# A change to a kernel

A Trainium2 kernel in raw Bass. Each change is traced through the code before it is run; then its result is given, and at the end why.

## The inputs

From the reference program:

~~~python
kernel_name = 'mk_dlrm_tower_d1_rec_r8_e8f7d6'
~~~

The reference program's inputs, by name, type and shape:

~~~text
dense_ctx: float32 [2048, 16]
ids: int32 [2048, 26]
tbl_0: float32 [1250, 32]
tbl_1: float32 [125000, 32]
tbl_2: float32 [1000, 32]
tbl_3: float32 [1250, 32]
tbl_4: float32 [1250, 32]
tbl_5: float32 [12500, 32]
tbl_6: float32 [12500, 32]
tbl_7: float32 [1250, 32]
tbl_8: float32 [125000, 32]
tbl_9: float32 [1250, 32]
tbl_10: float32 [1000, 32]
tbl_11: float32 [1250, 32]
tbl_12: float32 [12500, 32]
tbl_13: float32 [125000, 32]
tbl_14: float32 [1250, 32]
tbl_15: float32 [12500, 32]
tbl_16: float32 [1250, 32]
tbl_17: float32 [1250, 32]
tbl_18: float32 [125000, 32]
tbl_19: float32 [125000, 32]
tbl_20: float32 [1250, 32]
tbl_21: float32 [12500, 32]
tbl_22: float32 [12500, 32]
tbl_23: float32 [1250, 32]
tbl_24: float32 [1250, 32]
tbl_25: float32 [1250, 32]
W_top1: float32 [272, 512]
b_top1: float32 [512]
W_top2: float32 [512, 256]
b_top2: float32 [256]
W_top3: float32 [256, 1]
L0_rec_W1: float32 [128, 26, 26]
L0_rec_b1: float32 [128]
L0_rec_W2: float32 [128, 128, 26]
L0_rec_b2: float32 [128]
~~~

## The kernel

This version passes the check below. Parts that the changes do not touch are left out, as marked.

~~~python
from contextlib import ExitStack
import concourse.bass as bass
from concourse import mybir
P = 128
BATCH, FIELDS, DIM = 2048, 26, 32
TILES = BATCH // P
QUADS = P // DIM
DENSE, HID1, HID2 = 16, 512, 256
M1, M2 = HID1 // P, HID2 // P
HOT = [20, 23, 24, 25, 2, 10]
ORDER = [f for f in range(FIELDS) if f not in HOT] + HOT
HOTS = len(HOT)
COLD = FIELDS - HOTS
HOT_P, HOT_CHUNKS = 125, 10
HOT_CHUNKS_OF = [10, 10, 10, 10, 8, 8]
ROUNDS = [range(0, 3), range(3, 6)]
PARTS = 3
FIRST_HOT = 0
STACK = [(0, 0, 0), (DENSE, 1, 0), (2 * DENSE, 2, 0), (64, 0, 1), (64 + DENSE, 1, 1), (96, 0, 2)]
STACK_ROWS = 96 + DENSE
HALF = FIELDS // 2
K0, L0, U0, V0 = 0, 4, 8, 9
GROUP_OF = [(K0, L0), (L0, U0), (U0, V0), (V0, HALF)]
BLOCK = 32
WITHIN = sum((b - a) * (b - a + 1) // 2 for a, b in GROUP_OF)
KL, KLU = (L0 - K0) * (U0 - L0), U0 - K0
KEPT = KL + KLU
ACROSS = HALF * (HALF + 1) // 2 - WITHIN
ONE_AT, X_AT = WITHIN, BLOCK
NONE_AT = BLOCK + ACROSS
E_AT = 3 * BLOCK
ROWS = [E_AT + HALF, E_AT]
BASE = [0, ROWS[0]]
PAIRS = ROWS[0] + ROWS[1]
COLS = FIELDS + 1
C_ONE, C_B = HALF, HALF + 1
AT_HALF = [0, C_B]
S_0, S_1, S_OWN = 0, HALF + 1, 2 * (HALF + 1)
OWN_SLOTS = 3
OWN_BLOCKS = 2 * OWN_SLOTS
OWN_FIRST = OWN_BLOCKS - (HALF - U0)
S_E = S_OWN + OWN_SLOTS
NSLOT = S_E + HALF
SLOT_ONE = [S_0, S_1 + HALF]
N_PIECES = 2 * HALF + OWN_SLOTS
TERMS_W = [(b - a) * (HALF - (b - a)) for a, b in GROUP_OF]
TERMS_X = [(U0 - L0) * (HALF - U0) + HALF - V0, (L0 - K0) * (HALF - U0) + HALF - V0, KLU * (HALF - V0), 0]
TERMS = [w + x for w, x in zip(TERMS_W, TERMS_X)]
SPEC = [TERMS[0], TERMS[1], TERMS[2] + KEPT, TERMS[3] + KEPT]
AT_OWN = E_AT
AT_FH = AT_OWN + WITHIN
COMMON = AT_FH + HALF * HALF
WPACK = [[SPEC[g] + COMMON + SPEC[g + 1] for g in (0, 2)] for n in range(2)]
WPACK_AT = [[0, WPACK[0][0]], [sum(WPACK[0]), sum(WPACK[0]) + WPACK[1][0]]]
WPACK_ALL = sum(WPACK[0]) + sum(WPACK[1])
HR = DIM // 2
GR = 8
GROUPS = DIM // GR
GPH = GROUPS // 2
RW = 512 // 4
GX = [P, 2 + 2 * HALF, HALF]
GX_AT = [0, E_AT, E_AT]
GX_FIRST = [0, GX[0], GX[0] + GX[1]]
Z1_ROWS = [E_AT + GX[2], E_AT + GX[1]]
RING = 5
YS = 4
CROSS = [(0, (L0, U0), (K0, L0)), (KL, (U0, V0), (K0, U0)), (KEPT, (V0, HALF), (K0, V0))]
def group(q):
    return [g for g, (a, b) in enumerate(GROUP_OF) if a <= q < b][0]
def bank_columns(n, g):
    return (SPEC[g], 0) if g % 2 == 0 else (0, COMMON)
def within_row(q):
    row = 0
    for a, b in GROUP_OF:
        if q < b:
            return row + (q - a) * (q - a + 1) // 2, a
        row += (b - a) * (b - a + 1) // 2
def others(g):
    a, b = GROUP_OF[g]
    return [r for r in ((0, a, 0), (b, HALF, a)) if r[0] < r[1]]
def wait(engine, sem, count):
    if count > 0:
        engine.wait_ge(sem, count)
def build(nc, ap, tables, out):
    f32, bf16, f16, i32 = mybir.dt.float32, mybir.dt.bfloat16, mybir.dt.float16, mybir.dt.int32
    ALU, ACT = mybir.AluOpType, mybir.ActivationFunctionType
    ctx = ExitStack()
    with ctx:
        def sb(name, shape, dt=f32):
            return ctx.enter_context(nc.sbuf_tensor(name, shape, dt))
        def pb(name, shape):
            return ctx.enter_context(nc.psum_tensor(name, shape, f32))
        def sem(name):
            return ctx.enter_context(nc.semaphore(name))
# ... lines 95 to 100 left out
        cw = sb("cw", [P, N_PIECES, P])
        wz1 = sb("wz1", [P, 3, P])
        late = sb("late", [P, 2 * HID1 + M1 * HID2 + M1 * P + M2 * P + 2 * P + 2 * P])
        wt1 = late[:, 0:2 * HID1].rearrange("p (k m) -> p k m", k=2)
        at = 2 * HID1
        wt2 = late[:, at:at + M1 * HID2].rearrange("p (k m) -> p k m", k=M1)
# ... lines 107 to 123 left out
        one_hot = sb("one_hot", [P, HOT_CHUNKS, HOTS, P], bf16)
# ... lines 125 to 128 left out
        ids_b = [sb(f"ids_b{p}", [HOT_P, HOTS, P + 2], f16) for p in range(2)]
# ... lines 130 to 138 left out
        HOT_F = HOTS * HOT_CHUNKS * DIM
        hot_n = tt0_mem[0:HOT_P, WPACK_ALL:WPACK_ALL + HOT_F].rearrange("p (j c d) -> p j c d", j=HOTS, d=DIM)
        at = WPACK_ALL + HOT_F
        dense_flat = tt0_mem[:, at:at + TILES * DENSE]
        dense_n = dense_flat.rearrange("p (t f) -> p t f", f=DENSE)
        at += TILES * DENSE
        dense_part = [tt0_mem[:, at:at + TILES * DENSE].bitcast(bf16)[:, i * TILES * DENSE:(i + 1) * TILES * DENSE]
                      .rearrange("p (t f) -> p t f", f=DENSE) for i in range(2)]
        at += TILES * DENSE
        wz1_t = tt0_mem[:, at:at + 3 * P].rearrange("p (i h) -> p i h", h=P)
        assert at + 3 * P <= NSLOT * P
        wd = prod[0][:, :, :].rearrange("p r c -> p (r c)")[0:STACK_ROWS, 0:HID1]
        dense_s = prod[1][:, :, :].rearrange("p r c -> p (r c)")[:, 0:TILES * STACK_ROWS].rearrange(
            "p (t f) -> p t f", f=STACK_ROWS)
        H3, STRIPE, STRIPE_UV = HALF ** 3, max(TERMS), max(TERMS[2:])
        fold_mem = tt[1][:, :, :].rearrange("p s b -> p (s b)")
        fold_half = fold_mem[:, 0:2 * H3].rearrange("p (n x y d) -> p n x y d", n=2, x=HALF, y=HALF)
        fold_kl = fold_mem[:, 2 * H3:2 * H3 + 2 * U0 * STRIPE].rearrange("p (n x c) -> p n x c", n=2, x=U0)
        assert 2 * H3 + 2 * U0 * STRIPE <= NSLOT * P
        cb_own_turned = uv_mem[:, 0:OWN_SLOTS * P]
        fold_uv = uv_mem[:, :].rearrange("p (n x c) -> p n x c", n=2, x=HALF - U0)
        def fold_own(x0, x1, c0, c1):
            if x0 < U0:
                return fold_kl[:, :, x0:x1, c0:c1]
            return fold_uv[:, :, x0 - U0:x1 - U0, c0:c1]
        ids_d = nc.dram_tensor("hot_ids_16", (TILES, HOTS * P), f16, kind="Internal").ap()
        ps_t = [pb(f"ps_t{n}", [P, 1024]) for n in range(2)]
        ps_z = pb("ps_z", [P, 512])
        ps_1 = pb("ps_1", [P, 512])
        ps_e = pb("ps_e", [P, 512])
        ps_s = pb("ps_s", [P, 512])
        z1_ps, z2_ps = ps_z[:, 0:P], ps_z[:, P:2 * P]
        ps_2 = ps_1[:, 0:M2 * P]
        y_ps = ps_1[0:1, M2 * P:(M2 + 1) * P]
        e_ps = ps_e[:, 0:HR * COLS].rearrange("p (r s) -> p r s", s=COLS)
        last1_ps = [ps_t[m // 2][:, (m % 2) * 512:(m % 2) * 512 + P] for m in range(M1)]
        last2_ps = [ps_1[:, 0:P], ps_e[:, 0:P]]
        last_y_ps = ps_s[0:1, 0:P]
        dense_bank = [ps_z, ps_1, ps_e, ps_s]
        base_bank = [ps_z[:, :], ps_1[:, :], ps_e[:, :], ps_s[:, :], ps_t[0][:, 0:512], ps_t[0][:, 512:],
                     ps_t[1][:, 0:512], ps_t[1][:, 512:]]
        cw_bank = [ps_z, ps_1, ps_t[1][:, 512:]]
        s_idx, s_pack, s_w2, s_dense = sem("s_idx"), sem("s_pack"), [sem("s_w2a"), sem("s_w2b")], sem("s_dense")
        s_wz, s_hot, s_ids, s_wd, s_top = sem("s_wz"), sem("s_hot"), sem("s_ids"), sem("s_wd"), sem("s_top")
        s_small = sem("s_small")
        s_ident0, s_ident, s_rows = sem("s_ident0"), sem("s_ident"), sem("s_rows")
        s_parts = sem("s_parts")
        s_ids_d = sem("s_ids_d")
# ... lines 187 to 193 left out
        s_base_ps, s_base_ev = sem("s_base_ps"), sem("s_base_ev")
        s_fold = sem("s_fold")
        s_own_turned = sem("s_own_turned")
        s_cw_ps, s_cw_ev = sem("s_cw_ps"), sem("s_cw_ev")
        s_hot_parts = sem("s_hot_parts")
        s_wparts = sem("s_wparts")
        s_b2 = sem("s_b2")
        ids_ready = [sem(f"ids_ready{p}") for p in range(2)]
        gather_done = [[sem(f"gather_done{b}{n}") for n in range(2)] for b in range(RING)]
        et_done = sem("et_done")
        one_hot_ready = [sem(f"one_hot_ready{i}") for i in range(2)]
        rows_picked = [sem(f"rows_picked{i}") for i in range(2)]
        rows_placed = [sem(f"rows_placed{i}") for i in range(2)]
        bd_ready = sem("bd_ready")
        e_mirrored, e_read = sem("e_mirrored"), sem("e_read")
        prod_ready = [sem(f"prod_ready{h}") for h in range(2)]
        t_done = [sem(f"t_done{n}") for n in range(2)]
        t_copied = [sem(f"t_copied{n}") for n in range(2)]
        gx_ready = [sem(f"gx_ready{p}") for p in range(2)]
        z_done = sem("z_done")
# ... lines 214 to 220 left out
        MOVED = 16 * (HALF + 1)
        DENSE_TURNS = [range(t, t + 4) for t in range(0, TILES, 4)]
        pieces = [(cb_all[:, n, d, :], (S_0 + 1, S_1)[n] + d) for n in range(2) for d in range(HALF)]
        pieces += [(cb_own_turned[:, i * P:(i + 1) * P], S_OWN + i) for i in range(OWN_SLOTS)]
        CW_TURNS = [range(c, min(c + 4, N_PIECES)) for c in range(0, N_PIECES, 4)]
        LAST = TILES - 1
        def hot_count(t):
            return t - FIRST_HOT + 1
        def gathers_of(t, n):
            whole = HALF if n == 0 else HALF
            cold = HALF if n == 0 else HALF - HOTS
            return sum(whole if u < FIRST_HOT else cold for u in range(t % RING, t + 1, RING))
        block = ctx.enter_context(nc.Block())
        @block.sync
        def _(sp):
            sp.dma_start(idx_all[:, :, :], ap["idx"]).then_inc(s_idx, 16)
            sp.dma_start(ids_i[:, :], ap["hot_ids"]).then_inc(s_ids, 16)
            sp.dma_start(wpack_all, ap["wa"]).then_inc(s_pack, 16)
            sp.dma_start(wpack_t, ap["wb"]).then_inc(s_pack, 16)
            w2_half = [slice(i * HALF, (i + 1) * HALF) for i in range(2)]
            sp.dma_start(w2t[:, w2_half[0], :], ap["w2t"][:, w2_half[0], :]).then_inc(s_w2[0], 16)
            sp.dma_start(wd, ap["wd"]).then_inc(s_wd, 16)
            sp.dma_start(hot_n, ap["hot"]).then_inc(s_hot, 16)
            sp.dma_start(w2t[:, w2_half[1], :], ap["w2t"][:, w2_half[1], :]).then_inc(s_w2[1], 16)
            sp.dma_start(wz1[:, :, :], ap["za"]).then_inc(s_wz, 16)
            sp.dma_start(wz1_t, ap["zb"]).then_inc(s_wz, 16)
            sp.dma_start(small[:, :], ap["small"]).then_inc(s_small, 16)
            def spread_ids(t):
                for i in range(2):
                    wait(sp, one_hot_ready[i], hot_count(t - 2))
                sp.dma_start(ids_b[t % 2][:, :, 0:P], ids_d[t:t + 1, :].rearrange("a (j s) -> a j s", s=P)
                             .partition_broadcast(HOT_P).rearrange("p a j s -> p (a j) s")
                             ).then_inc(ids_ready[t % 2], 16)
            def move_gx(t):
                p, k = t % 2, t // 2
                sp.wait_ge(t_copied[0], GROUPS * (t + 1))
                wait(sp, z_done, t - 1)
                places = [gx[p], tt[p][:, SLOT_ONE[1], :], tt[p][:, SLOT_ONE[0], :]]
                for i, place in enumerate(places):
                    row, end = GX_FIRST[i], GX_FIRST[i] + GX[i]
                    while row < end:
                        d, a = row // HALF, row % HALF
                        count, at = min(HALF - a, end - row), GX_AT[i] + row - GX_FIRST[i]
                        sp.dma_start(place[at:at + count, :],
                                     tt[p][E_AT + a:E_AT + a + count, S_E + d, :]).then_inc(gx_ready[p], 16)
                        row += count
            def store_y(t):
                sp.wait_ge(y_ready, t + 1)
                sp.dma_start(out[t * P:(t + 1) * P, :].rearrange("b a -> a b"), y[:, t % YS, :]).then_inc(s_out[t % YS], 16)
            sp.wait_ge(s_hot_parts, 1)
            sp.dma_start(ids_d, ids_h[:, :]).then_inc(s_ids_d, 16)
            sp.wait_ge(s_ids_d, 16)
            spread_ids(0)
            spread_ids(1)
            sp.wait_ge(s_cw_ps, len(CW_TURNS))
            sp.dma_start(wt1[:, :, :], ap["wt1"]).then_inc(s_top, 16)
            sp.dma_start(wt2[:, :, :], ap["wt2"]).then_inc(s_top, 16)
            spread_ids(2)
            for t in range(TILES):
                if t + 3 < TILES:
                    spread_ids(t + 3)
                move_gx(t)
                if t >= 3:
                    store_y(t - 3)
            for t in range(TILES - 3, TILES):
                store_y(t)
            for i in range(YS):
                sp.wait_ge(s_out[i], 16 * (TILES // YS))
        @block.gpsimd
        def _(pool):
            nc.gpsimd.memset(ident[:, :], 0.0).then_inc(s_ident0, 1)
            pool.wait_ge(s_ident0, 1)
            nc.gpsimd.affine_select(out=ident[:, :], in_=ident[:, :], compare_op=ALU.not_equal, fill=1.0, base=0,
                                    pattern=[[-1, P]], channel_multiplier=1).then_inc(s_ident, 1)
            nc.gpsimd.iota(row_i[:, :], pattern=[[HOT_P, HOT_CHUNKS]], base=0, channel_multiplier=1
                           ).then_inc(s_rows, 1)
            pool.wait_ge(s_idx, 16)
            for t in range(TILES):
                b = t % RING
                if t == 2:
                    pool.wait_ge(s_base_ps, FIELDS)
                wait(pool, et_done, 2 * (t - RING + 1))
                for f in range(FIELDS if t < FIRST_HOT else COLD):
                    pool.indirect_dma_start(
                        out=gathered[:, b, f * DIM:(f + 1) * DIM], out_offset=None, in_=tables[f],
                        in_offset=bass.IndirectOffsetOnAxis(ap=idx_all[:, t, f:f + 1], axis=0),
                    ).then_inc(gather_done[b][f // HALF], 16)
        @block.vector
        def _(dve):
# ... lines 310 to 352 left out
            HOT_PARTS_DONE = 2 + 2 * PARTS - 1
# ... lines 354 to 363 left out
            def fold(second):
                for q in range(HALF):
                    row, p0 = within_row(q)
                    count = q - p0 + 1 - second
                    if count:
                        o = cb_all[:, :, :, row:row + count]
                        if second:
                            term = fold_half[:, :, q, p0:q, :].rearrange("p n y d -> p n d y")
                        else:
                            term = fold_half[:, :, p0:q + 1, q, :].rearrange("p n x d -> p n d x")
                        nc.vector.tensor_tensor(o, o, term, ALU.add)
                for row, (q0, q1), (p0, p1) in CROSS:
                    for n in range(2):
                        o = cb_all[:, n, :, X_AT + row:X_AT + row + (q1 - q0) * (p1 - p0)].rearrange(
                            "p d (y x) -> p d y x", x=p1 - p0)
                        if second:
                            term = fold_half[:, n, q0:q1, p0:p1, :].rearrange("p x y d -> p d x y")
                        else:
                            term = fold_half[:, n, p0:p1, q0:q1, :].rearrange("p x y d -> p d y x")
                        last = nc.vector.tensor_tensor(o, o, term, ALU.add)
                last.then_inc(s_fold, 1)
            def fold_kept(second):
                for q in range(HALF):
                    row, p0 = within_row(q)
                    g, count = group(q), q - p0 + 1 - second
                    if not count:
                        continue
                    size = GROUP_OF[g][1] - p0
                    fo = fold_own(p0, p0 + size, 0, TERMS_W[g]).rearrange("p n x (y d) -> p n x y d", y=size)
                    if second:
                        term = fo[:, :, q - p0, 0:q - p0, :].rearrange("p n y d -> p n d y")
                    else:
                        term = fo[:, :, 0:q - p0 + 1, q - p0, :].rearrange("p n x d -> p n d x")
                    for d0, d1, place in others(g):
                        o = cb_all[:, :, d0:d1, AT_OWN + row:AT_OWN + row + count]
                        nc.vector.tensor_tensor(o, o, term[:, :, place:place + d1 - d0, :], ALU.add)
                xs, ys = (GROUP_OF[1], GROUP_OF[0]) if second else (GROUP_OF[0], GROUP_OF[1])
                at = TERMS_W[int(second)]
                for n in range(2):
                    term = fold_own(*xs, at, at + (ys[1] - ys[0]) * (HALF - U0))[:, n, :, :].rearrange(
                        "p x (y d) -> p x y d", d=HALF - U0).rearrange(
                            "p x y d -> p d x y" if second else "p x y d -> p d y x")
                    o = cb_own[:, n, OWN_FIRST:, 0:KL].rearrange("p d (y x) -> p d y x", x=L0 - K0)
                    nc.vector.tensor_tensor(o, o, term, ALU.add)
                if second:
                    term = fold_own(U0, V0, TERMS_W[2], TERMS[2]).rearrange("p n x (y d) -> p n (x d) y", d=HALF - V0)
                else:
                    term = fold_own(K0, U0, TERMS[0] - (HALF - V0), TERMS[0]).rearrange("p n x d -> p n d x")
                o = cb_own[:, :, OWN_FIRST + V0 - U0:, KL:KEPT]
                last = nc.vector.tensor_tensor(o, o, term, ALU.add)
                last.then_inc(s_fold, 1)
            def one_hots(t, i):
                if i == 0:
                    dve.wait_ge(ids_ready[t % 2], 16 * (t // 2 + 1))
                wait(dve, rows_picked[i], hot_count(t - 1))
                fields = ROUNDS[i]
                js = slice(fields[0], fields[-1] + 1)
                for c in range(HOT_CHUNKS):
                    last = nc.vector.tensor_scalar(one_hot[0:HOT_P, c, js, :], ids_b[t % 2][:, js, 0:P],
                                                   row_no[:, c:c + 1], None, ALU.is_equal)
                last.then_inc(one_hot_ready[i], 1)
            def place_rows(t, i):
                dve.wait_ge(rows_picked[i], hot_count(t))
                fields = ROUNDS[i]
                nf = len(fields)
                f0 = (COLD + fields[0]) * DIM
                nc.vector.tensor_reduce(gathered[:, t % RING, f0:f0 + nf * DIM].rearrange("p (f k) -> p f k", k=DIM),
                                        ps_s[:, 0:nf * PARTS * DIM].rearrange("s (f i d) -> s f d i", i=PARTS, d=DIM),
                                        axis=mybir.AxisListType.X, op=ALU.add).then_inc(rows_placed[i], 1)
            def transposed(t, n):
                p, b = t % 2, t % RING
                wait(dve, bd_ready, t - 1)
                if n == 1:
                    for i in range(2):
                        wait(dve, rows_placed[i], hot_count(t))
                dve.wait_ge(gather_done[b][n], 16 * gathers_of(t, n))
                nc.vector.transpose(
                    et[p][:, :, AT_HALF[n]:AT_HALF[n] + HALF].rearrange("p r f -> p f r"),
                    gathered[:, b, n * HALF * DIM:(n + 1) * HALF * DIM].rearrange("p (f k) -> p f k", k=DIM)
                ).then_inc(et_done, 1)
            def mirrored_by(t, h, n):
                return t * 4 + (n * 2 + h if t == 0 else h * 2 + n) + 1
            def products(t, h, n):
                e = et[t % 2][:, h * HR:(h + 1) * HR, :]
                f0 = AT_HALF[n]
                dve.wait_ge(et_done, 2 * t + n + 1)
                if n == 0:
                    wait(dve, e_read, 2 * t + h)
                else:
                    wait(dve, prod_ready[1 - h], t + h)
                nc.vector.tensor_copy(e_ps[:, :, f0:f0 + HALF], e[:, :, f0:f0 + HALF]).then_inc(e_mirrored, 1)
                if n == 0:
                    wait(dve, t_done[1], GROUPS * (t - 1) + GPH * (h + 1))
                    nc.vector.tensor_copy(prod[h][:, :, E_AT:E_AT + HALF], e[:, :, 0:HALF])
                dve.wait_ge(e_mirrored, mirrored_by(t, h, n))
                def within(q):
                    row, p0 = within_row(q)
                    at, count = BASE[n] + row, q - p0 + 1
                    return nc.vector.tensor_tensor(
                        prod[h][:, :, at:at + count], e[:, :, f0 + p0:f0 + q + 1],
                        e_ps[:, :, f0 + q:f0 + q + 1].broadcast_to([P, HR, count]), ALU.mult)
                def across(row, q0, q1, p0, p1):
                    at, ny, nx = BASE[n] + X_AT + row, q1 - q0, p1 - p0
                    nc.vector.tensor_tensor(
                        prod[h][:, :, at:at + ny * nx].rearrange("p r (y x) -> p r y x", x=nx),
                        e[:, :, f0 + p0:f0 + p1].unsqueeze(2).broadcast_to([P, HR, ny, nx]),
                        e_ps[:, :, f0 + q0:f0 + q1].unsqueeze(3).broadcast_to([P, HR, ny, nx]), ALU.mult)
                for row, (q0, q1), (p0, p1) in CROSS:
                    across(row, q0, q1, p0, p1)
                for q in range(HALF):
                    last = within(q)
                if n == 0:
                    last.then_inc(e_read, 1)
                if n == 1:
                    last.then_inc(prod_ready[h], 1)
            for i in range(2):
                one_hots(0, i)
            transposed(0, 0)
            dve.wait_ge(s_prodc, 1)
            dve.wait_ge(s_ones, 1)
            dve.wait_ge(s_base_ev, FIELDS)
            place_rows(0, 0)
            products(0, 0, 0)
            place_rows(0, 1)
            products(0, 1, 0)
            transposed(0, 1)
            for h in range(2):
                products(0, h, 1)
            dve.wait_ge(s_own0, 1)
            fold(0)
            dve.wait_ge(s_fold, 1)
            fold(1)
            dve.wait_ge(s_fold, 2)
            fold_kept(0)
            dve.wait_ge(s_fold, 3)
            fold_kept(1)
            for i in range(2):
                one_hots(1, i)
            transposed(1, 0)
            place_rows(1, 0)
            products(1, 0, 0)
            place_rows(1, 1)
            transposed(1, 1)
            products(1, 0, 1)
            for n in range(2):
                products(1, 1, n)
            for i in range(2):
                one_hots(2, i)
            for i in range(2):
                place_rows(2, i)
            for s in range(1, TILES):
                if s >= 2:
                    for n in range(2):
                        products(s, 1, n)
                hot = s + 2 < TILES
                if hot:
                    one_hots(s + 2, 0)
                    one_hots(s + 2, 1)
                if s + 1 < TILES:
                    for n in range(2):
                        transposed(s + 1, n)
                if hot:
                    place_rows(s + 2, 0)
                if s + 1 < TILES:
                    for n in range(2):
                        products(s + 1, 0, n)
                if hot:
                    place_rows(s + 2, 1)
        @block.scalar
        def _(act):
            act.dma_start(dense_n, ap["dense"]).then_inc(s_dense, 16)
            def copy(dst, src):
                return nc.scalar.activation(dst, src, ACT.Copy)
            def zero(p):
                return nc.scalar.activation(bd[p][:, :, :, :].rearrange("p r q s -> p r (q s)"),
                                            ident[:, 0:QUADS * COLS].unsqueeze(1).broadcast_to([P, DIM, QUADS * COLS]),
                                            ACT.Copy, scale=0.0)
            act.wait_ge(s_ident, 1)
            zero(0).then_inc(s_zero, 1)
            for i, ts in enumerate(DENSE_TURNS):
                act.wait_ge(s_dn_ps, i + 1)
                copy(dense_t[:, ts[0] * P:(ts[-1] + 1) * P],
                     dense_bank[i][0:STACK_ROWS, 0:len(ts) * P]).then_inc(s_dn_ev, 1)
            act.wait_ge(s_own0, 1)
            for x in range(FIELDS):
                n, q = x // HALF, x % HALF
                g = group(q)
                bank, (common, spec) = base_bank[x % 8], bank_columns(n, g)
                act.wait_ge(s_base_ps, x + 1)
                copy(cb_all[:, 1 - n, q, 0:AT_FH], bank[:, common:common + AT_FH])
                copy(fold_half[:, n, q, :, :].rearrange("p y d -> p (y d)"),
# ... lines 555 to 559 left out
                copy(fold_own(q, q + 1, 0, TERMS[g])[:, 1 - n, :, :].rearrange("p x c -> p (x c)"),
                     bank[:, spec:spec + TERMS[g]]).then_inc(s_base_ev, 1)
            act.wait_ge(s_base_ps, FIELDS)
            zero(1).then_inc(s_zero, 1)
            act.wait_ge(s_small, 16)
            nc.scalar.mul(b2k[:, :], b2c, float(DIM)).then_inc(s_b2, 1)
            def diagonal(t, q):
                p = t % 2
                rows = slice(q * DIM, (q + 1) * DIM)
                if q == 0:
                    wait(act, t_done[1], GROUPS * (t - 1))
                    act.wait_ge(et_done, 2 * t + 2)
                    act.wait_ge(s_zero, min(t + 1, 2))
                last = copy(bd[p][rows, :, q, :], et[p][rows, :, :])
                if q == QUADS - 1:
                    last.then_inc(bd_ready, 1)
            def triples_out(t, g, n):
                p = t % 2
                if g == 0 and n == 0:
                    wait(act, z_done, t - 1)
                act.wait_ge(t_done[n], GROUPS * t + g + 1)
                samples = slice(g * GR, (g + 1) * GR)
                c, own = n * C_B, 2 * (1 - n) * BLOCK
                parts = [(0, E_AT, 0, (S_0, S_1)[n], (C_ONE, 0)[n], HALF + 1),
                         (0, BLOCK, E_AT, (S_1, S_0 + 1)[n], c, HALF),
                         (X_AT, BLOCK, own, S_OWN, c + U0 - OWN_FIRST, OWN_SLOTS),
                         (X_AT, BLOCK, own + BLOCK, S_OWN, c + U0 - OWN_FIRST + OWN_SLOTS, OWN_SLOTS)]
                if n == 0:
                    parts.append((E_AT, HALF, E_AT, S_E, C_B, HALF))
                for row, rows, at, s0, c0, count in parts:
                    last = copy(
                        tt[p][at:at + rows, s0:s0 + count, :].rearrange("p s (q r) -> p s q r", q=QUADS)[:, :, :, samples],
                        ps_t[n][row:row + rows, :].rearrange("p (r w) -> p r w", w=RW)[:, :, 0:QUADS * COLS].rearrange(
                            "p r (q s) -> p s q r", q=QUADS)[:, c0:c0 + count, :, :])
                last.then_inc(t_copied[n], 1)
            def z_out(t):
                act.wait_ge(z_done, t + 1)
                wait(act, top1_done, t)
                copy(z[:, 0, :], z1_ps)
                if t == 0:
                    act.wait_ge(s_b2, 1)
                nc.scalar.activation(z[:, 1, :], z2_ps, ACT.Identity, bias=b2k[:, 0:1]).then_inc(z_ready, 1)
            def h1_out(t):
                act.wait_ge(top1_done, t + 1)
                wait(act, top2_done, t)
                if t == 0:
                    act.wait_ge(s_wparts, 5)
                for m in range(M1):
                    last = nc.scalar.activation(h1[:, m, :], ps_1[:, m * P:(m + 1) * P], ACT.Relu,
                                                bias=bt1[:, m:m + 1])
                last.then_inc(h1_ready, 1)
            def h2_out(t):
                act.wait_ge(top2_done, t + 1)
                wait(act, y_done, t)
                for m in range(M2):
                    last = nc.scalar.activation(h2[:, m, :], ps_2[:, m * P:(m + 1) * P], ACT.Relu,
                                                bias=bt2[:, m:m + 1])
                last.then_inc(h2_ready, 1)
            def y_out(t):
                act.wait_ge(y_done, t + 1)
                wait(act, s_out[t % YS], 16 * (t // YS))
                copy(y[:, t % YS, :], last_y_ps if t == LAST else y_ps).then_inc(y_ready, 1)
            for q in range(QUADS):
                diagonal(0, q)
            for g in range(GROUPS):
                for n in range(2):
                    triples_out(0, g, n)
            act.wait_ge(s_fold, 4)
            copy(cb_own_turned.rearrange("p (s i c) -> p s i c", s=OWN_SLOTS, c=BLOCK), cb_own_blocks
                 ).then_inc(s_own_turned, 1)
            for i, turn_pieces in enumerate(CW_TURNS):
                act.wait_ge(s_cw_ps, i + 1)
                bank = cw_bank[i % 3]
                last = copy(cw[:, turn_pieces[0]:turn_pieces[-1] + 1, :].rearrange("p s h -> p (s h)"),
                            bank[:, 0:len(turn_pieces) * P])
                last.then_inc(s_cw_ev, 1)
            for q in range(QUADS):
                diagonal(1, q)
            for s in range(1, TILES):
                if s >= 2:
                    z_out(s - 2)
                triples_out(s, 0, 0)
                triples_out(s, 0, 1)
                if s >= 2:
                    h1_out(s - 2)
                triples_out(s, 1, 0)
                if s < LAST:
                    diagonal(s + 1, 0)
                triples_out(s, 1, 1)
                if s < LAST:
                    diagonal(s + 1, 1)
                triples_out(s, 2, 0)
                if s >= 2:
                    h2_out(s - 2)
                if s < LAST:
                    diagonal(s + 1, 2)
                triples_out(s, 2, 1)
                if s >= 2:
                    y_out(s - 2)
                if s < LAST:
                    diagonal(s + 1, 3)
                triples_out(s, 3, 0)
                triples_out(s, 3, 1)
            z_out(LAST - 1)
            h1_out(LAST - 1)
            h2_out(LAST - 1)
            y_out(LAST - 1)
            z_out(LAST)
            for m in range(M1):
                act.wait_ge(last1_done, m + 1)
                nc.scalar.activation(h1[:, m, :], last1_ps[m], ACT.Relu, bias=bt1[:, m:m + 1]
                                     ).then_inc(last1_ready, 1)
            for m in range(M2):
                act.wait_ge(last2_done, m + 1)
                nc.scalar.activation(h2[:, m, :], last2_ps[m], ACT.Relu, bias=bt2[:, m:m + 1]
                                     ).then_inc(last2_ready, 1)
            y_out(LAST)
        @block.tensor
        def _(pe):
# ... lines 679 to 686 left out
            for x in range(FIELDS):
# ... lines 688 to 690 left out
                if x < 4:
                    pe.wait_ge(s_dn_ev, x + 1)
                wait(pe, s_base_ev, x - 7)
                width = SPEC[g] + COMMON
                at = 0 if g % 2 == 0 else SPEC[g - 1]
                nc.tensor.matmul(base_bank[x % 8][:, 0:width], w2t[:, x, :], wpack[n][g // 2][:, at:at + width],
                                 start=True, stop=True).then_inc(s_base_ps, 1)
            pe.wait_ge(s_base_ev, FIELDS)
            def triples(t, g, n):
                p, h = t % 2, g // GPH
                if g % GPH == 0 and n == 0:
                    if h == 0:
                        pe.wait_ge(bd_ready, t + 1)
                    pe.wait_ge(prod_ready[h], t + 1)
                wait(pe, t_copied[n], GROUPS * t + g)
                for j in range(GR):
                    r = g * GR + j
                    last = nc.tensor.matmul(
                        ps_t[n][0:ROWS[n], j * RW:j * RW + QUADS * COLS],
                        prod[h][:, r - h * HR, BASE[n]:BASE[n] + ROWS[n]],
                        bd[p][:, r, :, :].rearrange("p q s -> p (q s)"), start=True, stop=True)
                last.then_inc(t_done[n], 1)
            def pick_rows(t, i):
                pe.wait_ge(one_hot_ready[i], hot_count(t))
                wait(pe, rows_placed[1 - i], hot_count(t) - (1 - i))
                for jj, j in enumerate(ROUNDS[i]):
                    chunks = HOT_CHUNKS_OF[j]
                    for c in range(chunks):
                        last = nc.tensor.matmul(ps_s[:, jj * PARTS * DIM:(jj + 1) * PARTS * DIM],
                                                one_hot[0:HOT_P, c, j, :],
                                                hot_table[:, j, c, :, :].rearrange("p i d -> p (i d)"),
                                                start=(c == 0), stop=(c == chunks - 1))
                last.then_inc(rows_picked[i], 1)
            def z2_part(t, lo, hi):
                p = t % 2
                if lo == 0:
                    for n in range(2):
                        pe.wait_ge(t_copied[n], GROUPS * (t + 1))
                    wait(pe, z_ready, t)
                for i in range(lo, hi):
                    nc.tensor.matmul(z2_ps, cw[:, i, :], tt[p][:, pieces[i][1], :],
                                     start=(i == 0), stop=(i == N_PIECES - 1))
            def z1_part(t):
                p = t % 2
                if t == 0:
                    pe.wait_ge(s_wz_added, 1)
                pe.wait_ge(gx_ready[p], MOVED * (t // 2 + 1))
                nc.tensor.matmul(z1_ps, wz1[:, 2, :], gx[p][:, :], start=True, stop=False)
                for n in range(2):
                    last = nc.tensor.matmul(z1_ps, wz1[0:Z1_ROWS[n], n, :], tt[p][0:Z1_ROWS[n], SLOT_ONE[n], :],
                                            start=False, stop=(n == 1))
                last.then_inc(z_done, 1)
            def top1(t):
                if t == 0:
                    pe.wait_ge(s_wparts, 5)
                    pe.wait_ge(s_top, 16 * 2)
                pe.wait_ge(z_ready, t + 1)
                wait(pe, y_ready, t)
                for m in range(M1):
                    cols = slice(m * P, (m + 1) * P)
                    nc.tensor.matmul(ps_1[:, cols], wt1d[:, cols], dense_t[:, t * P:(t + 1) * P],
                                     start=True, stop=False)
                    nc.tensor.matmul(ps_1[:, cols], wt1[:, 0, cols], z[:, 0, :], start=False, stop=False)
                    last = nc.tensor.matmul(ps_1[:, cols], wt1[:, 1, cols], z[:, 1, :], start=False, stop=True)
                last.then_inc(top1_done, 1)
            def top2(t):
                pe.wait_ge(h1_ready, t + 1)
                wait(pe, h2_ready, t)
                wait(pe, y_ready, t)
                for m in range(M2):
                    for c in range(M1):
                        last = nc.tensor.matmul(ps_2[:, m * P:(m + 1) * P], wt2[:, c, m * P:(m + 1) * P], h1[:, c, :],
                                                start=(c == 0), stop=(c == M1 - 1))
                last.then_inc(top2_done, 1)
            def top3(t):
                pe.wait_ge(h2_ready, t + 1)
                for c in range(M2):
                    last = nc.tensor.matmul(y_ps, wt3[:, c:c + 1], h2[:, c, :], start=(c == 0), stop=(c == M2 - 1))
                last.then_inc(y_done, 1)
            pe.wait_ge(s_hot_parts, 7)
            for i in range(2):
                pick_rows(0, i)
            pe.wait_ge(s_prodc, 1)
            for g in range(GROUPS):
                for n in range(2):
                    triples(0, g, n)
            for i, turn_pieces in enumerate(CW_TURNS):
                pe.wait_ge(s_fold, 4)
                if turn_pieces[-1] >= 2 * HALF:
                    pe.wait_ge(s_own_turned, 1)
                wait(pe, s_cw_ev, i - 2)
                bank = cw_bank[i % 3]
                if i == 2:
                    pe.wait_ge(t_copied[1], GROUPS)
                for j, c in enumerate(turn_pieces):
                    last = nc.tensor.transpose(bank[:, j * P:(j + 1) * P], pieces[c][0], ident[:, :])
                last.then_inc(s_cw_ps, 1)
            for i in range(2):
                pick_rows(1, i)
            pe.wait_ge(s_cw_ev, len(CW_TURNS))
            for s in range(1, TILES):
                hot = s + 2 < TILES
                triples(s, 0, 0)
                triples(s, 0, 1)
                if s >= 2:
                    top1(s - 2)
                z2_part(s - 1, 0, 4)
                triples(s, 1, 0)
                if s == 1:
                    pick_rows(2, 0)
                z2_part(s - 1, 4, 10)
                triples(s, 1, 1)
                if s == 1:
                    pick_rows(2, 1)
                z2_part(s - 1, 10, 15)
                triples(s, 2, 0)
                if s >= 2:
                    top2(s - 2)
                if hot:
                    pick_rows(s + 2, 0)
                triples(s, 2, 1)
                z2_part(s - 1, 15, 22)
                if s >= 2:
                    top3(s - 2)
                triples(s, 3, 0)
                if hot:
                    pick_rows(s + 2, 1)
                triples(s, 3, 1)
                z2_part(s - 1, 22, N_PIECES)
                z1_part(s - 1)
            z2_part(LAST, 0, 4)
            top1(LAST - 1)
            z2_part(LAST, 4, 14)
            top2(LAST - 1)
            z2_part(LAST, 14, 22)
            top3(LAST - 1)
            z2_part(LAST, 22, N_PIECES)
            z1_part(LAST)
            for m in range(M1):
                nc.tensor.matmul(last1_ps[m], wt1d[:, m * P:(m + 1) * P], dense_t[:, LAST * P:],
                                 start=True, stop=False)
            pe.wait_ge(z_ready, TILES)
            for m in range(M1):
                cols = slice(m * P, (m + 1) * P)
# ... lines 835 to 847 left out
            for i in range(2):
                pe.wait_ge(rows_placed[i], hot_count(LAST))
            for c in range(M2):
                pe.wait_ge(last2_ready, c + 1)
                last = nc.tensor.matmul(last_y_ps, wt3[:, c:c + 1], h2[:, c, :], start=(c == 0), stop=(c == M2 - 1))
            last.then_inc(y_done, 1)
TABLES = [f"tbl_{f}" for f in ORDER]
ONE, ZERO = FIELDS * FIELDS, FIELDS * FIELDS + 1
# ... lines 856 to 882 left out
        def terms(w, at, ys, ds, width=None, place=0):
            (y0, y1), (d0, d1) = ys, ds
            width = width or d1 - d0
            w[at:at + (y1 - y0) * width].reshape(y1 - y0, width)[:, place:place + d1 - d0] = \
                w1q[f0 + y0:f0 + y1, f0 + d0:f0 + d1]
            return at + (y1 - y0) * width
# ... lines 889 to 915 left out
    def second(codes):
        single = (codes >= ONE) | (codes % (FIELDS + 1) == 0)
        return np.where(single, ZERO, codes)
# ... lines 919 to 929 left out
    hot = np.zeros((HOT_P, HOTS, HOT_CHUNKS, DIM), np.float32)
# ... lines 931 to 942 left out
def kernel(**inputs):
# ... lines 944 to 949 left out
    for name, a in laid_out({k: np.asarray(v) for k, v in inputs.items()}).items():
        arrays[f"in_{name}"] = a
        ap[name] = nc.dram_tensor(f"in_{name}", a.shape, mybir.dt.from_np(a.dtype), kind="ExternalInput").ap()
    out = nc.dram_tensor("out", (BATCH, 1), mybir.dt.float32, kind="ExternalOutput").ap()
# ... lines 954 to 957 left out
~~~

## The check

Each version is built for the chip and then run in the instruction-level simulator with its race detector on. The run must end, and the outputs must be finite and agree with the reference within bounds. A version can fail by a data race, a semaphore race, a deadlock, NaN or inf, wrong values, a read of memory that it has not written, or a refusal by the build. The simulator fills memory that was never written with NaN and refuses most reads of bytes that still belong to an earlier tile.

## Change 1, to the kernel above

~~~diff
--- before.py
+++ after.py
@@ -177,7 +177,7 @@
         dense_bank = [ps_z, ps_1, ps_e, ps_s]
         base_bank = [ps_z[:, :], ps_1[:, :], ps_e[:, :], ps_s[:, :], ps_t[0][:, 0:512], ps_t[0][:, 512:],
                      ps_t[1][:, 0:512], ps_t[1][:, 512:]]
-        cw_bank = [ps_z, ps_1, ps_t[1][:, 512:]]
+        cw_bank = [ps_z, ps_1]
         s_idx, s_pack, s_w2, s_dense = sem("s_idx"), sem("s_pack"), [sem("s_w2a"), sem("s_w2b")], sem("s_dense")
         s_wz, s_hot, s_ids, s_wd, s_top = sem("s_wz"), sem("s_hot"), sem("s_ids"), sem("s_wd"), sem("s_top")
         s_small = sem("s_small")
@@ -201,7 +201,7 @@
         ids_ready = [sem(f"ids_ready{p}") for p in range(2)]
         gather_done = [[sem(f"gather_done{b}{n}") for n in range(2)] for b in range(RING)]
         et_done = sem("et_done")
-        one_hot_ready = [sem(f"one_hot_ready{i}") for i in range(2)]
+        one_hot_ready = sem("one_hot_ready")
         rows_picked = [sem(f"rows_picked{i}") for i in range(2)]
         rows_placed = [sem(f"rows_placed{i}") for i in range(2)]
         bd_ready = sem("bd_ready")
@@ -246,8 +246,7 @@
             sp.dma_start(wz1_t, ap["zb"]).then_inc(s_wz, 16)
             sp.dma_start(small[:, :], ap["small"]).then_inc(s_small, 16)
             def spread_ids(t):
-                for i in range(2):
-                    wait(sp, one_hot_ready[i], hot_count(t - 2))
+                wait(sp, one_hot_ready, hot_count(t - 2))
                 sp.dma_start(ids_b[t % 2][:, :, 0:P], ids_d[t:t + 1, :].rearrange("a (j s) -> a j s", s=P)
                              .partition_broadcast(HOT_P).rearrange("p a j s -> p (a j) s")
                              ).then_inc(ids_ready[t % 2], 16)
@@ -272,10 +271,8 @@
             sp.wait_ge(s_ids_d, 16)
             spread_ids(0)
             spread_ids(1)
+            spread_ids(2)
             sp.wait_ge(s_cw_ps, len(CW_TURNS))
-            sp.dma_start(wt1[:, :, :], ap["wt1"]).then_inc(s_top, 16)
-            sp.dma_start(wt2[:, :, :], ap["wt2"]).then_inc(s_top, 16)
-            spread_ids(2)
             for t in range(TILES):
                 if t + 3 < TILES:
                     spread_ids(t + 3)
@@ -412,16 +409,14 @@
                 o = cb_own[:, :, OWN_FIRST + V0 - U0:, KL:KEPT]
                 last = nc.vector.tensor_tensor(o, o, term, ALU.add)
                 last.then_inc(s_fold, 1)
-            def one_hots(t, i):
-                if i == 0:
-                    dve.wait_ge(ids_ready[t % 2], 16 * (t // 2 + 1))
-                wait(dve, rows_picked[i], hot_count(t - 1))
-                fields = ROUNDS[i]
-                js = slice(fields[0], fields[-1] + 1)
+            def one_hots(t):
+                dve.wait_ge(ids_ready[t % 2], 16 * (t // 2 + 1))
+                for i in range(2):
+                    wait(dve, rows_picked[i], hot_count(t - 1))
                 for c in range(HOT_CHUNKS):
-                    last = nc.vector.tensor_scalar(one_hot[0:HOT_P, c, js, :], ids_b[t % 2][:, js, 0:P],
+                    last = nc.vector.tensor_scalar(one_hot[0:HOT_P, c, :, :], ids_b[t % 2][:, :, 0:P],
                                                    row_no[:, c:c + 1], None, ALU.is_equal)
-                last.then_inc(one_hot_ready[i], 1)
+                last.then_inc(one_hot_ready, 1)
             def place_rows(t, i):
                 dve.wait_ge(rows_picked[i], hot_count(t))
                 fields = ROUNDS[i]
@@ -435,7 +430,7 @@
                 wait(dve, bd_ready, t - 1)
                 if n == 1:
                     for i in range(2):
-                        wait(dve, rows_placed[i], hot_count(t))
+                        dve.wait_ge(rows_placed[i], hot_count(t))
                 dve.wait_ge(gather_done[b][n], 16 * gathers_of(t, n))
                 nc.vector.transpose(
                     et[p][:, :, AT_HALF[n]:AT_HALF[n] + HALF].rearrange("p r f -> p f r"),
@@ -476,8 +471,7 @@
                     last.then_inc(e_read, 1)
                 if n == 1:
                     last.then_inc(prod_ready[h], 1)
-            for i in range(2):
-                one_hots(0, i)
+            one_hots(0)
             transposed(0, 0)
             dve.wait_ge(s_prodc, 1)
             dve.wait_ge(s_ones, 1)
@@ -489,46 +483,35 @@
             transposed(0, 1)
             for h in range(2):
                 products(0, h, 1)
+            one_hots(1)
             dve.wait_ge(s_own0, 1)
             fold(0)
+            place_rows(1, 0)
             dve.wait_ge(s_fold, 1)
             fold(1)
+            transposed(1, 0)
+            place_rows(1, 1)
+            transposed(1, 1)
+            for n in range(2):
+                products(1, 0, n)
             dve.wait_ge(s_fold, 2)
             fold_kept(0)
             dve.wait_ge(s_fold, 3)
             fold_kept(1)
-            for i in range(2):
-                one_hots(1, i)
-            transposed(1, 0)
-            place_rows(1, 0)
-            products(1, 0, 0)
-            place_rows(1, 1)
-            transposed(1, 1)
-            products(1, 0, 1)
-            for n in range(2):
-                products(1, 1, n)
-            for i in range(2):
-                one_hots(2, i)
-            for i in range(2):
-                place_rows(2, i)
             for s in range(1, TILES):
-                if s >= 2:
-                    for n in range(2):
-                        products(s, 1, n)
-                hot = s + 2 < TILES
-                if hot:
-                    one_hots(s + 2, 0)
-                    one_hots(s + 2, 1)
+                for n in range(2):
+                    products(s, 1, n)
+                if s == 1:
+                    one_hots(2)
                 if s + 1 < TILES:
                     for n in range(2):
+                        place_rows(s + 1, n)
                         transposed(s + 1, n)
-                if hot:
-                    place_rows(s + 2, 0)
+                if s + 2 < TILES:
+                    one_hots(s + 2)
                 if s + 1 < TILES:
                     for n in range(2):
                         products(s + 1, 0, n)
-                if hot:
-                    place_rows(s + 2, 1)
         @block.scalar
         def _(act):
             act.dma_start(dense_n, ap["dense"]).then_inc(s_dense, 16)
@@ -624,41 +607,47 @@
             for g in range(GROUPS):
                 for n in range(2):
                     triples_out(0, g, n)
+            for q in range(QUADS):
+                diagonal(1, q)
+            for g in range(GPH):
+                for n in range(2):
+                    triples_out(1, g, n)
             act.wait_ge(s_fold, 4)
             copy(cb_own_turned.rearrange("p (s i c) -> p s i c", s=OWN_SLOTS, c=BLOCK), cb_own_blocks
                  ).then_inc(s_own_turned, 1)
             for i, turn_pieces in enumerate(CW_TURNS):
                 act.wait_ge(s_cw_ps, i + 1)
-                bank = cw_bank[i % 3]
+                bank = cw_bank[i % 2]
                 last = copy(cw[:, turn_pieces[0]:turn_pieces[-1] + 1, :].rearrange("p s h -> p (s h)"),
                             bank[:, 0:len(turn_pieces) * P])
                 last.then_inc(s_cw_ev, 1)
+            act.dma_start(wt1[:, :, :], ap["wt1"]).then_inc(s_top, 16)
+            act.dma_start(wt2[:, :, :], ap["wt2"]).then_inc(s_top, 16)
+            for g in range(GPH, GROUPS):
+                for n in range(2):
+                    triples_out(1, g, n)
             for q in range(QUADS):
-                diagonal(1, q)
-            for s in range(1, TILES):
-                if s >= 2:
-                    z_out(s - 2)
+                diagonal(2, q)
+            for s in range(2, TILES):
+                z_out(s - 2)
                 triples_out(s, 0, 0)
                 triples_out(s, 0, 1)
-                if s >= 2:
-                    h1_out(s - 2)
+                h1_out(s - 2)
                 triples_out(s, 1, 0)
+                triples_out(s, 1, 1)
                 if s < LAST:
                     diagonal(s + 1, 0)
-                triples_out(s, 1, 1)
+                triples_out(s, 2, 0)
+                h2_out(s - 2)
                 if s < LAST:
                     diagonal(s + 1, 1)
-                triples_out(s, 2, 0)
-                if s >= 2:
-                    h2_out(s - 2)
+                triples_out(s, 2, 1)
+                y_out(s - 2)
                 if s < LAST:
                     diagonal(s + 1, 2)
-                triples_out(s, 2, 1)
-                if s >= 2:
-                    y_out(s - 2)
+                triples_out(s, 3, 0)
                 if s < LAST:
                     diagonal(s + 1, 3)
-                triples_out(s, 3, 0)
                 triples_out(s, 3, 1)
             z_out(LAST - 1)
             h1_out(LAST - 1)
@@ -711,7 +700,7 @@
                         bd[p][:, r, :, :].rearrange("p q s -> p (q s)"), start=True, stop=True)
                 last.then_inc(t_done[n], 1)
             def pick_rows(t, i):
-                pe.wait_ge(one_hot_ready[i], hot_count(t))
+                pe.wait_ge(one_hot_ready, hot_count(t))
                 wait(pe, rows_placed[1 - i], hot_count(t) - (1 - i))
                 for jj, j in enumerate(ROUNDS[i]):
                     chunks = HOT_CHUNKS_OF[j]
@@ -774,47 +763,52 @@
             for g in range(GROUPS):
                 for n in range(2):
                     triples(0, g, n)
+                if g == 2:
+                    pick_rows(1, 0)
+            pick_rows(1, 1)
+            for g in range(GPH):
+                for n in range(2):
+                    triples(1, g, n)
+            pe.wait_ge(s_fold, 4)
             for i, turn_pieces in enumerate(CW_TURNS):
-                pe.wait_ge(s_fold, 4)
                 if turn_pieces[-1] >= 2 * HALF:
                     pe.wait_ge(s_own_turned, 1)
-                wait(pe, s_cw_ev, i - 2)
-                bank = cw_bank[i % 3]
-                if i == 2:
-                    pe.wait_ge(t_copied[1], GROUPS)
+                wait(pe, s_cw_ev, i - 1)
+                bank = cw_bank[i % 2]
                 for j, c in enumerate(turn_pieces):
                     last = nc.tensor.transpose(bank[:, j * P:(j + 1) * P], pieces[c][0], ident[:, :])
                 last.then_inc(s_cw_ps, 1)
-            for i in range(2):
-                pick_rows(1, i)
+            triples(1, GPH, 0)
+            triples(1, GPH, 1)
+            pick_rows(2, 0)
             pe.wait_ge(s_cw_ev, len(CW_TURNS))
-            for s in range(1, TILES):
-                hot = s + 2 < TILES
+            z2_part(0, 0, 10)
+            triples(1, GPH + 1, 0)
+            pick_rows(2, 1)
+            z2_part(0, 10, 20)
+            triples(1, GPH + 1, 1)
+            z2_part(0, 20, N_PIECES)
+            z1_part(0)
+            for s in range(2, TILES):
+                hot = s + 1 < TILES
                 triples(s, 0, 0)
+                if hot:
+                    pick_rows(s + 1, 0)
                 triples(s, 0, 1)
-                if s >= 2:
-                    top1(s - 2)
+                top1(s - 2)
                 z2_part(s - 1, 0, 4)
                 triples(s, 1, 0)
-                if s == 1:
-                    pick_rows(2, 0)
+                if hot:
+                    pick_rows(s + 1, 1)
                 z2_part(s - 1, 4, 10)
                 triples(s, 1, 1)
-                if s == 1:
-                    pick_rows(2, 1)
                 z2_part(s - 1, 10, 15)
                 triples(s, 2, 0)
-                if s >= 2:
-                    top2(s - 2)
-                if hot:
-                    pick_rows(s + 2, 0)
+                top2(s - 2)
                 triples(s, 2, 1)
                 z2_part(s - 1, 15, 22)
-                if s >= 2:
-                    top3(s - 2)
+                top3(s - 2)
                 triples(s, 3, 0)
-                if hot:
-                    pick_rows(s + 2, 1)
                 triples(s, 3, 1)
                 z2_part(s - 1, 22, N_PIECES)
                 z1_part(s - 1)
~~~

### Trace

1. Hunks in order.
- `cw_bank` drops from three PSUM banks to `[ps_z, ps_1]`.
- `one_hot_ready` becomes one semaphore instead of two.
- SP: `spread_ids` waits once; `spread_ids(2)` moves before the `s_cw_ps` wait; the `wt1`/`wt2` DMAs leave SP.
- DVE: `one_hots(t)` covers all six hot fields; `transposed` uses `dve.wait_ge`; `one_hots(1)` moves ahead of the folds, and `place_rows(1, *)`, `transposed(1, *)` and `products(1, 0, *)` move among them; the steady loop is reordered.
- ACT: `diagonal(1, *)` and `triples_out(1, 0..1, *)` move before `s_fold >= 4`; the `wt1`/`wt2` DMAs arrive; the loop starts at 2.
- PE: `pick_rows(1, *)` and `triples(1, 0..1, *)` move before the `cw` transposes; the loop starts at 2 and picks `s + 1`.

2. `cw` banks. `N_PIECES` = 29, so there are 8 turns, the last of one piece. Turn i uses bank i%2 and waits `s_cw_ev >= i-1`. Turn 2 reuses ps_z after eviction count 1, which is turn 0; turn 7 waits 6, which covers turn 5 on ps_1. The dropped `t_copied[1]` wait belonged to `ps_t[1]`, no longer a target. Base use of both banks is closed by `pe.wait_ge(s_base_ev, FIELDS)`. Closed.

3. Merged semaphore. `one_hots(t)` raises `one_hot_ready` to t+1 at its last instruction, after both halves. `pick_rows(t, i)` waits t+1. `one_hots(1)` waits for both `rows_picked` at 1, so `one_hot` is not overwritten early. `spread_ids(2)` waits 1 before it reuses `ids_b[0]`; `spread_ids(3)` waits 2. Only DVE increments it. Closed.

4. Does the start deadlock? PE `pick_rows(1, 0)`, after `triples(0, 2, *)`, waits `one_hot_ready >= 2` and `rows_placed[1] >= 1`. DVE issues both `place_rows(0, *)` and `one_hots(1)` without needing tile 1. `pick_rows(1, 1)` waits `rows_placed[0] >= 2`, from `place_rows(1, 0)`, which needs only `pick_rows(1, 0)`. Then `place_rows(1, 1)` and `transposed(1, 1)` bring `et_done` to 4, so `diagonal(1, 0)` goes. `products(1, 0, 0)` needs `e_read >= 2` and `t_done[1] >= 2`, both from tile 0; the mirror counts are 5 and then 6, matching `mirrored_by(1,0,0)` and `(1,0,1)`. `prod_ready[0]` reaches 2. No cycle.

5. `wt1`/`wt2` on ACT. The old code waited for `s_cw_ps` 8 before overwriting `late`. ACT has passed `s_cw_ps >= 8` in its eviction loop before issuing them. `s_top` still totals 32 for `top1(0)`. Closed.

6. What memory do the early `triples_out(1, g, n)` copies write? `tt[1]`. Does anything else live there? `fold_mem = tt[1][:, :, :].rearrange("p s b -> p (s b)")` holds `fold_half` and `fold_kl`. With HALF 13, `H3` is 2197, so `fold_half` occupies columns 0..4393. `TERMS_W` is [36, 36, 12, 36] and `TERMS_X` is [24, 24, 32, 0], giving `TERMS` = [60, 60, 44, 36] and `STRIPE` = 60. `fold_kl` takes 2·8·60 = 960 columns, 4394..5353. At 128 columns a slot that is slots 34 to 41.

7. Who reads those columns, and when? `fold(0)` and `fold(1)` read `fold_half`; `fold_kept(0)` and `fold_kept(1)` read `fold_own`, which for `x0 < U0` returns `fold_kl`. DVE order is now `fold(0)`, `place_rows(1, 0)`, `fold(1)`, `transposed(1, 0)`, `place_rows(1, 1)`, `transposed(1, 1)`, `products(1, 0, 0..1)`, `fold_kept(0)`, `fold_kept(1)`. So the `fold_kl` reads come after the increment of `prod_ready[0]` to 2.

8. What gates ACT's first write? `triples_out(1, 0, 0)` waits `z_done` at 0 (skipped) and `t_done[0] >= 5`. That count comes from PE's `triples(1, 0, 0)`, which waits `bd_ready >= 2`, `prod_ready[0] >= 2` and `t_copied[0] >= 4`. None depends on `fold_kept`. For `fold_half`, `fold(1)` precedes those products, and `dve.wait_ge(s_fold, 2)` comes only afterwards; the VectorE queue is strict FIFO as the Trainium skill describes, and several later waited products lie between, so this half is at worst secondary.

9. Do the addresses really meet? For n = 0 the extra part is `(E_AT, HALF, E_AT, S_E, C_B, HALF)`. `E_AT` = 96; `S_OWN` = 28, `S_E` = 31, `NSLOT` = 44. The write covers partitions 96..108, slots 31..43, samples 0..7 of each 32-column quadrant for g = 0 and 8..15 for g = 1. Slots 34..41 of those partitions are `fold_kl`. `fold_kept` reads `fold_kl` on every partition, 96..108 included. The sample subset still hits: slot 35 starts at column 4480, so its columns 4480..4487 are written, and `fold_kl` offsets 86..93 there are x=1, c=26..33, which are below `TERMS_W[0]` = 36 and are read as group 0 terms by both folds.

10. Could another wait order them? `act.wait_ge(s_fold, 4)` now follows these copies; `pe.wait_ge(s_fold, 4)` follows `triples(1, 0..1, *)`. DVE waits on nothing from tile-1 `triples_out` before `fold_kept`. The engines are independent and ordered only through semaphores, as the Trainium skill's overview says. ACT write against DVE read is therefore unordered. `fold_kept` is dozens of adds, while 8 matmuls suffice to release the first copy, so real overlap is also likely.

11. Remaining places. Steady loop, s = 2: PE `pick_rows(3, 0)` needs `one_hot_ready` 4, from `one_hots(3)` at DVE s = 1; `place_rows(3, *)` at s = 2 then feeds `transposed(3, *)`, and ACT's `diagonal(3, 0)` follows `triples_out(2, 1, 1)`, after which PE has only `z2_part` and `triples(2, 2, 0)` to run. No cycle. Last trip s = 15: no pick, no one-hots, no diagonal; the tail is unchanged, and its `rows_placed` waits of 16 are met by `place_rows(15, *)` at s = 14.

12. Weighing. Bank rotation, merged semaphore, weight loads and queue order hold. The early `triples_out(1, ...)` copies overwrite `fold_kl` inside `tt[1]` while `fold_kept` may still read it, with no semaphore path. Wrong `cb_all` values could follow, but the unordered accesses come first and hold on any schedule, before the transposes use the result. Forecast: a data race between ACT writes and DVE reads of `tt[1]`. Lines left out allocate `tt`, but the printed alias fixes the overlap.

Verdict before the run: it fails with a data race (chance of passing: 3 in 100).

### Result

The version failed with a data race.

~~~text
RaceCondition: Single-core race (core 0)
WRITE(tt1) without proper synchronization with prior op READ(tt1) which is DVE instruction #207, but this WRITE is only synchronized with DVE instructions through #204.
Prior Instruction I-1636 : DVE TensorTensor out=[dt.float32@late_set+611:[[3328, 128], [1664, 2], [128, 9], [1, 3]]] in=[dt.float32@late_set+611:[[3328, 128], [1664, 2], [128, 9], [1, 3]], dt.float32@tt1_set+4412:[[5632, 128], [480, 2], [1, 9], [60, 3]]] op=AluOpType.add 
Current Instruction I-3432 : ACT Activation out=[dt.float32@tt1_set+544640:[[5632, 13], [32, 52], [1, 8]]] in=[dt.float32@ps_t0_set+98318:[[1024, 13], [1, 13], [27, 4], [128, 8]], 0, 1, 0] func=ActivationFunctionType.Copy  update:S[t_copied0]++1
~~~

## Trying a fix

Steps 6 to 10 found this. The refused ACT write starts at partition 96, slot 31 of tt1, raising t_copied0; DVE #207 reads tt1+4412, fold_kl offset 18. Synchronization ends at #204. ACT must await s_fold at 4 before these copies; PE's early matmuls stay.

~~~diff
--- before.py
+++ after.py
@@ -610,8 +610,8 @@
             for q in range(QUADS):
                 diagonal(1, q)
+            act.wait_ge(s_fold, 4)
             for g in range(GPH):
                 for n in range(2):
                     triples_out(1, g, n)
-            act.wait_ge(s_fold, 4)
             copy(cb_own_turned.rearrange("p (s i c) -> p s i c", s=OWN_SLOTS, c=BLOCK), cb_own_blocks
                  ).then_inc(s_own_turned, 1)
~~~

The count 4 comes from the last add of fold_kept(1), so every fold read of tt[1] precedes the first tile-1 copy. The risk is a cycle: DVE reaches that add through tile-0 copies, pick_rows(1, 1) and products(1, 0, 1), none of which needs triples_out(1, ...). PE merely holds triples(1, 1, 0) on t_copied. A fault hidden in left-out lines remains possible, but the other printed waits hold. Chance of passing: 88 in 100.

The patched version passed the check.

The pass confirms that waiting for `s_fold` at 4 before the tile-1 copies cures the fault and closes no cycle in the simulator; the patched version was not run on a chip. It adds more order than needed: the n = 1 copies and the first four copies of each n = 0 call write no `fold_kl` column. A wait inside `triples_out`, just before its first tile-1 `S_E` copy, would leave the first four copies of `triples_out(1, 0, 0)` free, while the n = 1 copies would still stand behind it in ACT's queue. That variant was not run.

## Why change 1 failed

The rule is the Trainium skill's overview: engines run independently and only semaphores order them. A count raised in `products(1, 0, 1)` cannot cover reads that DVE issues after it. In the kernel before the change, `act.wait_ge(s_fold, 4)` came before every tile-1 `triples_out`. On a chip ACT could overwrite fold terms before DVE adds them; not run there, but the missing order is real.

The trace in hindsight. The forecast was right, and steps 6 to 10 decided it. Step 9 is false in "read as group 0 terms by both folds": for x=1, c=26..33 only `fold_kept(0)` reads those columns (q = 2 and 3); `fold_kept(1)` reads only c=0..8 of that row in group 0. Step 11 is false in "PE has only `z2_part` and `triples(2, 2, 0)` to run": `top2(0)`, `triples(2, 2, 1)`, `top3(0)`, `triples(2, 3, 0)`, `triples(2, 3, 1)` and `z1_part(1)` also remain, which does not alter the result. Step 8's doubt about `fold_half` is settled by the failing run: the refused copy is the last of five in `triples_out(1, 0, 0)`, and the earlier ones wrote `fold_half` columns without a report. The patched version's wait covers those reads as well. Its pass bears out the bank and semaphore steps, in the simulator only.

To carry over. When a write is moved ahead of a wait, list every view that shares the bytes it writes, and check that some remaining semaphore chain orders the write after each earlier read or write of those bytes on another engine; for those on its own engine a wait or an explicit drain is often required too.
